# A change to a kernel

A Trainium2 kernel in raw Bass. Each change is traced through the code before it is run; then its result is given, and at the end why.

## The inputs

From the reference program:

~~~python
kernel_name = 'mk_recurrent_d2_jaxref_r8_69b37c'
~~~

The reference program's inputs, by name, type and shape:

~~~text
L0_attn_x: float32 [8, 512, 128]
L0_attn_Wq: float32 [128, 128]
L0_attn_bq: float32 [128]
L0_attn_Wk: float32 [128, 128]
L0_attn_bk: float32 [128]
L0_attn_Wv: float32 [128, 128]
L0_attn_bv: float32 [128]
L0_ffn_gate: float32 [128, 8]
L0_ffn_W1: float32 [8, 128, 256]
L0_ffn_b1: float32 [8, 256]
L0_ffn_W2: float32 [8, 256, 128]
L0_ffn_b2: float32 [8, 128]
L1_attn_norm_w: float32 [128]
L1_attn_in_proj_w: float32 [512, 128]
L1_attn_conv_w: float32 [256, 4]
L1_attn_conv_b: float32 [256]
L1_attn_x_proj_w: float32 [40, 256]
L1_attn_dt_proj_w: float32 [256, 8]
L1_attn_dt_proj_b: float32 [256]
L1_attn_A_log: float32 [256, 16]
L1_attn_D: float32 [256]
L1_attn_out_proj_w: float32 [128, 256]
L1_ffn_centroids: float32 [8, 128]
L1_ffn_gamma: float32 [8, 128]
L1_ffn_beta: float32 [8, 128]
L1_ffn_W1: float32 [8, 512, 128]
L1_ffn_b1: float32 [8, 512]
L1_ffn_W2: float32 [8, 128, 512]
L1_ffn_b2: float32 [8, 128]
~~~

## The kernel

This version passes the check below. Parts that the changes do not touch are left out, as marked.

~~~python
from contextlib import ExitStack
import numpy as np
import concourse.bass as bass
from concourse import mybir
F32 = mybir.dt.float32
BF16 = mybir.dt.bfloat16
I32, U32 = mybir.dt.int32, mybir.dt.uint32
ALU = mybir.AluOpType
ACT = mybir.ActivationFunctionType
AX = mybir.AxisListType
NB, T, D = 8, 512, 128
NT = T // 128
E = 8
H0, H1 = 256, 512
NCH = E * H0 // 128
ST = (T - E) // 128 + E
NG = -(-ST // 4)
HC = H1 // 128
DI, NS, TAPS, RANK = 256, 16, 4, 8
NH = DI // 128
STEPS = NS * NH
EPS = 1e-5
PAIRED = 1 + (NB - 3) // 2 * 2
PER = NCH // E
BANKS = 4
BANKS_OF = {"A": (0, 1), "F": (0, 1), "C": (1, 2, 3), "H": (2, 3)}
DECAYS = 4
STATES = 4
def chunk_steps():
    out = []
    for c in range(NCH + PER):
        if c < NCH:
            out.append(("h", c))
        if c >= PER and (c + 1) % PER == 0:
            out.append(("m", c // PER - 1))
    return out
# ... lines 37 to 53 left out
def group_tiles(k):
    return range(4 * k, min(4 * k + 4, ST))
def each(name, n):
    return [(name, i) for i in range(n)]
PLAN = [
# ... lines 59 to 71 left out
    ("A", 0.2180, 0.8074, chunk_steps()),
# ... lines 73 to 87 left out
    ("F", 0.0000, 0.8000, tile_steps()),
# ... lines 89 to 93 left out
LATER = {"pe": {}, "act": {("H", "sc"): 1, ("H", "hT"): 1, ("F", "silu"): 2}, "dve": {("A", "o"): 1, ("F", "silu"): 2, ("C", "op"): 1, ("A", "gl"): 1, ("A", "ln0"): -1, ("C", "y"): -2}, "pool": {("C", "op"): 2, ("H", "ln1"): 1}}
PLACES = [(max(0.0, start + (end - start) * k / len(steps)), g, s) for g, start, end, steps in PLAN for k, s in enumerate(steps)]
PLACES.sort(key=lambda x: x[0])
ORDER = [(g, s) for _, g, s in PLACES]
H_FIRST = 0.300
RAMP = [(g, s) for _, g, s in sorted(PLACES, key=lambda x: x[0] - H_FIRST * (x[1] == "H"))]
def order_of(it):
    return RAMP if it.reg is None and it.plus < 0 else ORDER
assert ORDER.index(("A", ("gT", 0))) < ORDER.index(("A", ("s", NT - 1)))
NO_BANK = {("A", k) for k in ("xin", "ln0", "gate", "silu")} | {
    ("H", k) for k in ("keep", "fetch", "ln1", "u", "ln", "du", "put")} | {("C", "xr"), ("C", "y")} | {
    ("F", k) for k in ("w", "ld", "st", "get", "ft", "silu")}
AHEAD = {"A": 2, "H": 1, "F": 0, "C": -1}
def groups_of(it):
    return "".join(g for g in "AHFC" if 0 <= it + AHEAD[g] < NB)
def slots(groups, engine):
    late = LATER[engine]
    out = [[] for _ in range(STEPS)]
    for t, g, s in PLACES:
        if g in groups:
            out[max(0, min(STEPS - 1, int(t * STEPS) + late.get((g, s[0]), 0)))].append((g, s))
    return out
JOBS = {g: [s for gg, s in ORDER if gg == g and (g, s[0]) not in NO_BANK] for g in "AHFC"}
BANK = {}
TURN = dict.fromkeys(BANKS_OF.values(), 0)
for _g, _s in ORDER:
    if (_g, _s[0]) not in NO_BANK:
        BANK[_g, _s] = BANKS_OF[_g][TURN[BANKS_OF[_g]] % len(BANKS_OF[_g])]
        TURN[BANKS_OF[_g]] += 1
IN_BANK = {g: [[s for s in JOBS[g] if BANK[g, s] == k] for k in range(BANKS)] for g in "AHFC"}
LINKS = {("dve", "A"): 32, ("dve", "H"): 48, ("pool", "A"): 2, ("pool", "H"): 8}
class Batch:
    def __init__(self, eng, reg, plus, products=None):
        self.eng, self.reg, self.plus = eng, reg, plus
        self.products = {1: reg} if products is None else products
    def __add__(self, n):
        return Batch(self.eng, self.reg, self.plus + n, self.products)
    def of(self, k, more=0):
        if self.reg is None:
            return self.plus * k + more
        if k not in self.products:
            self.products[k] = self.eng.snap(self.reg * k)
        return self.products[k] + (self.plus * k + more)
    def is_(self, n):
        return self.reg is None and self.plus == n
CONSTS = {
    "ident": np.eye(128, dtype=np.float32),
    "rowsel": np.tile(np.eye(32, dtype=np.float32), (3, 1)),
    "before": np.triu(np.ones((128, 128), np.float32), 1),
    "full": np.tile(np.arange(4, dtype=np.float32) * 128, (128, 1)),
    "tile_no": np.arange(ST, dtype=np.float32)[None],
    "first": np.tile(np.arange(E, 0, -1, dtype=np.float32), (128, NT, 1)).reshape(128, NT * E),
}
def build(nc, ins, out, xs_dram, ys_dram, kept_dram):
    nc.disable_value_cache = True
    ctx = ExitStack()
    with ctx:
        def sb(name, shape, dt=F32):
            return ctx.enter_context(nc.sbuf_tensor(name, shape, dt))
        def sem(name):
            return ctx.enter_context(nc.semaphore(name))
# ... lines 155 to 157 left out
        W = {"b1r": hs[0:96, 0], "b2r": hs[0:96, 1, 0:D], "before": hs[:, 1, D:D + 128]}
        betaM = hsT[:].rearrange("p a b -> p (a b)")[:, 0:E * 96]
# ... lines 160 to 162 left out
        sel_b = sb("sel_b", [96, 32], BF16)
        ident_b = sb("ident_b", [128, 128], BF16)
        mask_b = sb("mask_b", [128, 128], BF16)
# ... lines 166 to 169 left out
        ident = W["ident"]
        b1p = sb("b1p", [96, H1], BF16)
        b2p = sb("b2p", [96, D], BF16)
        before_b = sb("before_b", [128, 128], BF16)
# ... lines 174 to 197 left out
        gm = sb("gm", [128, NT])
        gr = sb("gr", [128, NT])
        gt = sb("gt", [128, NT, E])
        gp = sb("gp", [128, NT, E])
        eq = sb("eq", [128, NT, E])
        oh1 = sb("oh1", [128, NT, E])
# ... lines 204 to 238 left out
        diagD = sb("diagD", [128, 128])
        y1 = sb("y1", [128, T])
        dA = sb("dA", [128, DECAYS, T])
        st = sb("st", [128, STATES, T])
        Cs = sb("Cs", [128, 2, T])
        work = [ctx.enter_context(nc.psum_tensor(f"work{k}", [128, T], F32)) for k in range(BANKS)]
        b_row = [ctx.enter_context(nc.psum_tensor(f"b_row{k}", [128, T], F32)) for k in range(2)]
        dbu0 = ctx.enter_context(nc.psum_tensor("dbu0", [128, T], F32))
        yacc = ctx.enter_context(nc.psum_tensor("yacc", [128, T], F32))
        loads = {k: sem("load_" + k) for k in ("small", "ffn0", "mamba", "ffn1")}
# ... lines 249 to 251 left out
        prep_act, prep_pe, prep_dve, prep_own, prep_memset = (sem("prep_" + k) for k in ("act", "pe", "dve", "own", "memset"))
        sig = {n: sem(n) for n in (
            "x_in", "stats", "mean0", "rstd0", "xn0", "smax", "g_in", "g_exp", "gates", "gT", "hot",
            "siluA_e", "acc", "x1", "mean1", "rstd1", "xn1", "ht", "cv", "pos", "put", "go", "sp_go", "kept", "xr", "xs_ld", "w_ld0", "w_ld1", "xs_zero", "ys_out0", "ys_out1", "got", "ec", "ez", "bc_hi", "bc3",
            "ab", "e_out", "e_one", "sp", "du0", "du1", "a_exp", "alpha", "r0", "r1", "siluF_e",
            "g1", "B_in", "dA", "dBu", "scan", "P", "y_sum0", "y_sum1", "y0", "y1", "yo", "opx", "s1", "ot", "out")}
        ys_out = (sig["ys_out0"], sig["ys_out1"])
        w_ld = (sig["w_ld0"], sig["w_ld1"])
        def stores_of(half):
            return len(range(half, NG, 2))
        def weights_of(half):
            return len(range(half, ST, 2))
        def since(eng, semaphore, value):
            if not isinstance(value, int) or value > 0:
                eng.wait_ge(semaphore, value)
        def filled(eng, g, step, b):
            eng.wait_ge(ready[g], b.of(len(JOBS[g]), JOBS[g].index(step) + 1))
        def emptied(eng, g, step, b):
            k = BANK[g, step]
            eng.wait_ge(free[g][k], b.of(len(IN_BANK[g][k]), IN_BANK[g][k].index(step) + 1))
        def bank_free(eng, g, step, it, groups):
            k = BANK[g, step]
            def jobs_of(present):
                return [(gg, s) for gg, s in order_of(it) if gg in present and BANK.get((gg, s)) == k]
            run = jobs_of(groups)
            at = run.index((g, step))
            if at:
                gg, s = run[at - 1]
                emptied(eng, gg, s, it + AHEAD[gg])
            else:
                before = jobs_of(groups_of(it.plus - 1) if it.reg is None else "AHF")
                if before:
                    gg, s = before[-1]
                    emptied(eng, gg, s, it + (AHEAD[gg] - 1))
        def row_of(n):
            return sel_b[:, n:n + 1].broadcast_to([96, 128])
        def bank(g, step):
            return work[BANK[g, step]]
        def tiles(ap):
            return ap.rearrange("p (i d) -> p i d", i=NT)
        class Link:
            def __init__(self, eng, who, g, b):
                self.eng, self.key, self.b, self.n = eng, (who, g), b, 0
            def __call__(self, ins):
                self.n += 1
                assert self.n <= LINKS[self.key], self.key
                ins.then_inc(chain[self.key], 1)
                self.eng.wait_ge(chain[self.key], self.b.of(LINKS[self.key], self.n))
            def end(self):
                if self.n < LINKS[self.key]:
                    self.eng.sem_inc(chain[self.key], LINKS[self.key] - self.n)
        def run(eng, body, after_first=None, before_scan=None):
            const = Batch(eng, None, 0)
            for it in range(-2, 1):
                body(const + it, it % 2, groups_of(it))
                if it == -2 and after_first:
                    after_first()
                if it == -1 and before_scan:
                    before_scan()
            with eng.Fori(1, PAIRED, 2) as reg:
                it = Batch(eng, reg, 0)
                body(it, 1, "AHFC")
                body(it + 1, 0, "AHFC")
            for it in range(PAIRED, NB + 1):
                body(const + it, it % 2, groups_of(it))
        block = ctx.enter_context(nc.Block())
        LOADS = {"small": ["ident", "rowsel", "first", "before", "full", "tile_no", "wqT", "wkT", "wvT", "bq", "bk", "bv", "gate"],
                 "ffn0": ["w1a", "b1a", "w2a", "b2a"],
                 "mamba": ["norm_w", "winT", "conv_w", "conv_b", "xpBC", "dtpT", "dtb", "alog", "dskip",
                           "woutT"],
                 "ffn1": ["centT", "gammaT", "betaT", "w1f", "b1r", "w2f", "b2r"]}
        @block.sync
        def _(sp):
            def load_x(b):
                n = b.of(1)
                if b.reg is not None:
                    n = nc.s_assert_within(n, 3, NB - 1, skip_runtime_bounds_check_because="the loop ends before the last batch")
                sp.dma_start(x_in[:], ins["x"][0][n].rearrange("(i p) d -> p i d", p=128)
                             ).then_inc(sig["x_in"], 16)
            def body(it, par, groups):
                for k in {1, 16, 16 * NG, 16 * NT, len(JOBS["F"])} | {len(x) for x in IN_BANK["F"]}:
                    it.of(k)
                for g, step in order_of(it):
                    name, k = step
                    if g == "F" and g in groups:
                        b = it
                        tiles_k = min(4, ST - 4 * k)
                        if name == "w":
                            if k == 0:
                                sp.wait_ge(sig["pos"], b.of(1, 1))
                                if b.is_(0):
                                    sp.wait_ge(prep_dve, 4)
                            if k >= 2:
                                filled(sp, g, ("h", k - 2), b)
# ... lines 346 to 394 left out
            for part, names in LOADS.items():
                for name in names:
                    sp.dma_start(W[name][96:96 + RANK] if name == "dtpT" else W[name][:], ins[name][0]).then_inc(loads[part], 16)
            sp.wait_ge(prep_dve, 1)
            for k in range(NG):
                n = min(4, ST - 4 * k)
                sp.dma_start(xs_dram[4 * k:4 * k + n].rearrange("i p d -> p i d"), fe[:, 0:n]).then_inc(sig["xs_zero"], 16)
            run(sp, body)
            sp.wait_ge(sig["out"], 16 * NB)
        @block.tensor
        def _(pe):
            mm = nc.tensor.matmul
            pe.wait_ge(loads["small"], 16 * len(LOADS["small"]))
            pe.wait_ge(prep_dve, 1)
            def a_step(g, step, it, par, groups):
                b = it + AHEAD[g]
                name, i = step
# ... lines 412 to 429 left out
                                  start=True, stop=True)
                elif name == "s":
                    if i == 0:
                        emptied(pe, g, ("q", 0), b)
                        emptied(pe, g, ("k", 0), b)
                    mm(w[:], qT[:, i * 128:(i + 1) * 128], kT, start=True, stop=False)
                    last = mm(w[:, i * 128:(i + 1) * 128], ident_b[:], mask_b[:], start=False, stop=True)
# ... lines 437 to 530 left out
            def f_step(step, it, par, groups):
# ... lines 532 to 567 left out
                elif name == "c":
                    if i == 0:
                        pe.wait_ge(sig["bc3"], b.of(1, 1))
                    mm(w[:], row_of(NS + i), bc3[:, par], start=True, stop=True).then_inc(ready[g], 1)
            def spread(n, b, par):
                if n == 0:
                    pe.wait_ge(sig["bc3"], b.of(1, 1))
                since(pe, sig["scan"], b.of(STEPS, NH * (n - 1)))
                mm(b_row[n % 2][:], row_of(n), bc3[:, par], start=True, stop=True).then_inc(sig["B_in"], 1)
            def add_state(n, b, par):
                s = NH * n
                if n == 0:
                    since(pe, sig["yo"], b.of(1))
                    mm(yacc[:], diagD[:], u[:, par, 0], start=True, stop=False)
                pe.wait_ge(sig["P"], b.of(STEPS, s + 1))
                mm(yacc[:], ident[:], st[:, s % STATES], start=False, stop=(n == NS - 1)).then_inc(sig["y_sum0"], 1)
            def project(it, groups):
                b, par = it + -1, 1 - f_par[0]
                bank_free(pe, "C", ("op", 0), it, groups)
                pe.wait_ge(sig["yo"], b.of(1, 1))
                for t in range(NT):
                    for h in range(NH):
                        last = mm(bank("C", ("op", 0))[:, t * 128:(t + 1) * 128], du[:, par, h, t * 128:(t + 1) * 128],
                                  W["woutT"][:, h * 128:(h + 1) * 128], start=(h == 0), stop=(h == NH - 1))
                last.then_inc(ready["C"], 1)
            def do(g, step, it, par, groups):
                if g in "AH":
                    a_step(g, step, it, 1 - par, groups)
                elif g == "F":
                    f_step(step, it, par, groups)
                elif step[0] == "op":
                    project(it, groups)
            def body(it, par, groups):
                f_par[0] = par
                if "F" not in groups:
                    if "C" in groups:
                        add_state(NS - 1, it + -1, 1 - par)
                    for g, step in order_of(it):
                        if g in groups:
                            do(g, step, it, par, groups)
                    return
                if it.is_(0):
                    spread(0, it, par)
                deal = slots(groups, "pe")
                for s in range(STEPS):
                    n, h = divmod(s, NH)
                    if h == 0:
                        if n + 1 < NS:
                            spread(n + 1, it, par)
                        if n:
                            add_state(n - 1, it, par)
                        elif "C" in groups:
                            add_state(NS - 1, it + -1, 1 - par)
                    for g, step in deal[s]:
                        do(g, step, it, par, groups)
                if "H" in groups:
                    spread(0, it + 1, 1 - par)
            def beta_products():
                pe.wait_ge(loads["ffn1"], 16 * len(LOADS["ffn1"]))
                pe.wait_ge(prep_dve, 3)
                for e in range(E):
                    last = mm(yacc[0:96], betaM[:, e * 96:(e + 1) * 96], W["w1f"][:, e * H1:(e + 1) * H1],
                              start=(e == 0), stop=(e == E - 1))
                last.then_inc(prep_pe, 1)
            def weights_wait():
                pe.wait_ge(prep_dve, 4)
            run(pe, body, beta_products, weights_wait)
        @block.scalar
        def _(act):
            def go(out, in_, func, **k):
                return nc.scalar.activation(out, in_, func, **k)
            def a_step(g, step, b, par):
# ... lines 640 to 655 left out
                elif name == "gl":
                    act.wait_ge(sig["g_in"], b.of(1, 1))
                    go(gp[:], gt[:], ACT.Exp).then_inc(sig["g_exp"], 1)
                elif name == "q":
                    filled(act, g, step, b)
# ... lines 661 to 744 left out
            def decay(s, b, par):
                n, h = divmod(s, NH)
                if n == 0:
                    act.wait_ge(sig["du%d" % h], b.of(1, 1))
                since(act, sig["scan"], b.of(STEPS, s - DECAYS + 1))
                go(dA[:, s % DECAYS], delta[:, par, h], ACT.Exp, scale=Aneg[:, h * NS + n:h * NS + n + 1]
                   ).then_inc(sig["dA"], 1)
            def do(g, step, it, par):
                if g in "AH":
                    a_step(g, step, it + AHEAD[g], 1 - par)
                elif g == "F":
                    f_step(step, it, par)
            def body(it, par, groups):
                if "F" in groups:
                    if it.is_(0):
                        decay(0, it, par)
                        decay(1, it, par)
                    deal = slots(groups, "act")
                    for s in range(STEPS):
                        if s + 2 < STEPS:
                            decay(s + 2, it, par)
                        elif "H" in groups:
                            decay(s + 2 - STEPS, it + 1, 1 - par)
                        for g, step in deal[s]:
                            do(g, step, it, par)
                else:
                    for g, step in order_of(it):
                        if g in groups:
                            do(g, step, it, par)
            def decay_rates():
                act.wait_ge(loads["mamba"], 16 * len(LOADS["mamba"]))
                go(Aneg[:], W["alog"][:], ACT.Exp).then_inc(prep_act, 1)
            def prepare():
                act.wait_ge(prep_dve, 5)
            act.wait_ge(loads["small"], 16 * len(LOADS["small"]))
            go(bqs[:], W["bq"][:], ACT.Copy, scale=1.0 / D)
            run(act, body, decay_rates, prepare)
        @block.vector
        def _(dve):
            V = nc.vector
            lk = {}
            def spread8(ap):
                return ap.unsqueeze(2).broadcast_to([128, NT, E])
            def moments(g, x, signal):
                for t in range(NT):
                    last = V.bn_stats(stats[:, t], x[:, t])
                lk[g](last)
                dve.sem_inc(sig["stats"], 1)
                for t in range(NT):
                    last = V.bn_aggr(mv[:, t], stats[:, t])
                last.then_inc(sig[signal], 1)
            def first_max(g, p, m, e, hot):
                lk[g](V.tensor_reduce(m[:], p[:], AX.X, ALU.max))
                lk[g](V.tensor_tensor(e[:], p[:], spread8(m[:]), ALU.is_equal))
                lk[g](V.tensor_tensor(e[:], e[:], tiles8(W["first"]), ALU.mult))
                lk[g](V.tensor_reduce(gr[:], e[:], AX.X, ALU.max))
                lk[g](V.tensor_tensor(hot[:], e[:], spread8(gr[:]), ALU.is_equal))
            def tiles8(t):
                return t[:].rearrange("p (i e) -> p i e", e=E)
            def split_rest(g, step, b, dst, head, signal):
                w = bank(g, step)
                dve.wait_ge(sig[head], b.of(1, 1))
                lk[g](V.tensor_tensor(w[0:96], w[0:96], dst, ALU.subtract))
                V.tensor_copy(dst[32:64], w[32:64])
                lk[g](V.tensor_copy(midp[64:96], w[64:96]))
                V.tensor_tensor(dst[64:96], w[64:96], midp[64:96], ALU.subtract).then_inc(sig[signal], 1)
                dve.wait_ge(sig[signal], b.of(1, 1))
                dve.sem_inc(free[g][BANK[g, step]], 1)
            def a_step(g, step, b, par):
# ... lines 814 to 828 left out
                elif name == "s":
                    filled(dve, g, step, b)
                    V.tensor_reduce(nmax[:, i:i + 1], w[:], AX.X, ALU.max, negate=True).then_inc(sig["smax"], 1)
                elif name == "gl":
                    filled(dve, g, step, b)
                    wl = w[:, 0:NT * E].rearrange("p (i e) -> p i e", e=E)
                    lk[g](V.tensor_reduce(gm[:], wl, AX.X, ALU.max))
                    V.tensor_tensor(gt[:], wl, spread8(gm[:]), ALU.subtract).then_inc(sig["g_in"], 1)
                    dve.wait_ge(sig["g_in"], b.of(1, 1))
                    dve.sem_inc(fr, 1)
                elif name == "gate":
                    dve.wait_ge(sig["g_exp"], b.of(1, 1))
                    emptied(dve, g, ("gl", 0), b)
                    lk[g](V.tensor_reduce(gm[:], gp[:], AX.X, ALU.add))
                    lk[g](V.reciprocal(gr[:], gm[:]))
                    lk[g](V.tensor_tensor(gp[:], gp[:], spread8(gr[:]), ALU.mult))
                    first_max(g, gp, gm, eq, oh1)
                    lk[g](V.scalar_tensor_tensor(gt[:], oh1[:], -4.0, gp[:], ALU.mult, ALU.add))
                    first_max(g, gt, gm, eq, oh2)
                    lk[g](V.tensor_tensor(oh1[:], oh1[:], oh2[:], ALU.add))
                    lk[g](V.tensor_tensor(gp[:], gp[:], oh1[:], ALU.mult))
# ... lines 850 to 852 left out
                    since(dve, ready[g], b.of(len(JOBS[g]), JOBS[g].index(("gT", 0)) + 1 - len(JOBS[g])))
                    V.tensor_tensor(gates[:], gp[:], spread8(gr[:]), ALU.mult).then_inc(sig["gates"], 1)
                elif name == "m":
                    if i == 0:
# ... lines 857 to 896 left out
                    lk[g](V.tensor_scalar(cv[:, i], w[:], cw[:, k:k + 1], W["conv_b"][:, i:i + 1], ALU.mult, ALU.add))
# ... lines 898 to 947 left out
            def f_step(step, b, par):
                g = "F"
                name, i = step
                if name == "ft":
                    dve.wait_ge(sig["r0"], b.of(1, 1))
                    V.tensor_tensor(fe[:], fe[:], xn1_tok[:, par], ALU.add).then_inc(sig["r1"], 1)
                    dve.wait_ge(sig["r1"], b.of(1, 1))
                elif name == "silu":
                    dve.wait_ge(sig["siluF_e"], b.of(1, 1))
                    V.scalar_tensor_tensor(g1[:], g1[:], 1.0, fe[:], ALU.add, ALU.mult).then_inc(sig["g1"], 1)
            def scan_input(s, b, par):
                n, h = divmod(s, NH)
                if n == 0:
                    dve.wait_ge(sig["du%d" % h], b.of(1, 1))
                if h == 0:
                    dve.wait_ge(sig["B_in"], b.of(NS, n + 1))
                    since(dve, sig["scan"], b.of(STEPS, s - NH + 1))
                else:
                    dve.wait_ge(sig["dBu"], b.of(STEPS, s))
                V.tensor_tensor((dbu0, b_row[n % 2])[h][:], b_row[n % 2][:], du[:, par, h], ALU.mult).then_inc(sig["dBu"], 1)
            def scan(s, b):
                n, h = divmod(s, NH)
                dve.wait_ge(sig["dA"], b.of(STEPS, s + 1))
                dve.wait_ge(sig["dBu"], b.of(STEPS, s + 1))
                since(dve, sig["y_sum%d" % h], b.of(NS, n - STATES // NH + 1))
                V.tensor_tensor_scan(st[:, s % STATES], dA[:, s % DECAYS], (dbu0, b_row[n % 2])[h][:], 0.0,
                                     ALU.mult, ALU.add).then_inc(sig["scan"], 1)
            def c_step(step, b, par):
                if step[0] == "y":
                    dve.wait_ge(sig["y_sum0"], b.of(NS, NS))
                    V.tensor_tensor(du[:, par, 0], yacc[:], zg[:, par, 0], ALU.mult).then_inc(sig["y0"], 1)
                    dve.wait_ge(sig["y_sum1"], b.of(NS, NS))
                    dve.wait_ge(sig["y0"], b.of(1, 1))
                    V.scalar_tensor_tensor(yacc[:], u[:, par, 1], W["dskip"][:, 1:2], y1[:], ALU.mult, ALU.add
                                           ).then_inc(sig["y1"], 1)
                    dve.wait_ge(sig["y1"], b.of(1, 1))
                    V.tensor_tensor(du[:, par, 1], yacc[:], zg[:, par, 1], ALU.mult).then_inc(sig["yo"], 1)
                elif step[0] == "op":
                    filled(dve, "C", step, b)
                    since(dve, sig["out"], b.of(16))
                    r = tiles(bank("C", step)[:])
                    V.tensor_tensor(r, r, xn1_tok[:, par], ALU.add).then_inc(sig["opx"], 1)
                    dve.wait_ge(sig["opx"], b.of(1, 1))
                    dve.wait_ge(sig["g1"], b.of(1, 1))
                    V.scalar_tensor_tensor(ot[:], r, 0.5, g1[:], ALU.mult, ALU.mult).then_inc(sig["s1"], 1)
                    dve.wait_ge(sig["s1"], b.of(1, 1))
                    dve.sem_inc(free["C"][BANK["C", step]], 1)
            def do(g, step, it, par, groups):
                if g in "AH":
                    a_step(g, step, it + AHEAD[g], 1 - par)
                elif g == "F":
                    f_step(step, it, par)
                else:
                    c_step(step, it + -1, 1 - par)
            def body(it, par, groups):
                for g in "AH":
                    lk[g] = Link(dve, "dve", g, it + AHEAD[g])
                if "F" in groups:
                    deal = slots(groups, "dve")
                    scan_input(0, it, par)
                    for s in range(STEPS):
                        if s + 1 < STEPS:
                            scan_input(s + 1, it, par)
                        scan(s, it)
                        for g, step in deal[s]:
                            do(g, step, it, par, groups)
                else:
                    for g, step in order_of(it):
                        if g in groups:
                            do(g, step, it, par, groups)
                for g in "AH":
                    if g in groups:
                        lk[g].end()
            def prepare():
                def own(ins):
                    own.n += 1
                    ins.then_inc(prep_own, 1)
                    dve.wait_ge(prep_own, own.n)
                own.n = 0
                def split(raw, parts, n):
                    own(V.tensor_copy(parts[:], raw))
                    own(V.tensor_tensor(raw, raw, parts[:], ALU.subtract))
                    V.tensor_copy(parts[32:64], raw[32:64])
                    own(V.tensor_copy(midp[64:96, 0:n], raw[64:96]))
                    own(V.tensor_tensor(parts[64:96], raw[64:96], midp[64:96, 0:n], ALU.subtract))
                dve.wait_ge(prep_pe, 1)
                for e in range(E):
                    V.tensor_scalar(W["w1f"][:, e * H1:(e + 1) * H1], W["w1f"][:, e * H1:(e + 1) * H1],
                                    W["gammaT"][:, e:e + 1], None, ALU.mult)
                own(V.tensor_tensor(W["b1r"], yacc[0:96], W["b1r"], ALU.add))
                split(W["b1r"], b1p, H1)
                split(W["b2r"], b2p, D)
                dve.sem_inc(prep_dve, 1)
                dve.wait_ge(prep_act, 1)
                V.tensor_scalar(Aneg[:], Aneg[:], -1.0, None, ALU.mult).then_inc(prep_dve, 1)
            def after_first():
                dve.wait_ge(loads["mamba"], 16 * len(LOADS["mamba"]))
                V.tensor_scalar(diagD[:], ident[:], W["dskip"][:, 0:1], None, ALU.mult)
                V.tensor_scalar(W["woutT"][:], W["woutT"][:], 0.5, None, ALU.mult)
                V.tensor_scalar(W["conv_w"][:], W["conv_w"][:], 0.5, None, ALU.mult)
                V.tensor_scalar(W["conv_b"][:], W["conv_b"][:], 0.5, None, ALU.mult)
                V.tensor_scalar(W["winT"][:], W["winT"][:], W["norm_w"][:], None, ALU.mult).then_inc(prep_dve, 1)
                dve.wait_ge(loads["ffn1"], 16 * len(LOADS["ffn1"]))
                V.memset(betaM, 0.0).then_inc(prep_memset, 1)
                dve.wait_ge(prep_memset, 1)
                for k in range(3):
                    for e in range(E):
                        c = e * 96 + 32 * k + e
                        last = V.tensor_copy(betaM[:, c:c + 1], W["betaT"][:, e:e + 1])
                last.then_inc(prep_dve, 1)
            V.memset(neghalf[:], -0.5)
            V.memset(eps[:], EPS)
            V.memset(fe[:], 0.0)
            V.memset(ones_b[:], 1.0)
            V.memset(ones8[:], 1.0)
            dve.wait_ge(loads["small"], 16 * len(LOADS["small"]))
            V.tensor_copy(sel_b[:], W["rowsel"][:])
            V.tensor_copy(ident_b[:], ident[:])
            V.tensor_copy(before_b[:], W["before"])
            V.tensor_scalar(mask_b[:], ident[:], -(2.0 ** 126), None, ALU.mult).then_inc(prep_dve, 1)
            run(dve, body, after_first, prepare)
        @block.gpsimd
        def _(pool):
            G = nc.gpsimd
            lk = {}
            def a_step(g, step, b, par):
                name, i = step
                if name in ("ln0", "ln1"):
                    k = name[2]
                    pool.wait_ge(sig["mean" + k], b.of(1, 1))
                    lk[g](G.tensor_tensor(ve[:], mv[:, :, 1], eps[:], ALU.add))
                    last = G.tensor_tensor(rstd[:], ve[:], neghalf[:], ALU.pow)
                    if name == "ln0":
                        last.then_inc(sig["rstd0"], 1)
                    else:
                        lk[g](last)
                        lk[g](G.tensor_tensor(q2[:], rstd[:], rstd[:], ALU.mult))
                        lk[g](G.tensor_tensor(q2[:], q2[:], mv[:, :, 1], ALU.mult))
                        lk[g](G.tensor_tensor(q2[:], q2[:], eps[:], ALU.add))
                        G.tensor_tensor(rstd2[:], q2[:], neghalf[:], ALU.pow).then_inc(sig["rstd1"], 1)
                elif name == "put":
                    if i == 0:
                        pool.wait_ge(sig["pos"], b.of(1, 1))
                        if b.is_(0):
                            pool.wait_ge(sig["xs_zero"], 16 * NG)
                        since(pool, sig["xs_ld"], b.of(16 * NG))
                        pool.sem_inc(sig["go"], 1)
                    G.indirect_dma_start(xs_dram.rearrange("i p d -> (i p) d"),
                                         bass.IndirectOffsetOnAxis(pos[:, par, i:i + 1], 0),
                                         xn1_tok[:, par, i], None).then_inc(sig["put"], 16)
            def f_step(step, b, par):
                g = "F"
                name, i = step
                if name == "get":
                    if i == 0:
                        for k in range(2):
                            pool.wait_ge(ys_out[k], b.of(16 * stores_of(k), 16 * stores_of(k)))
                        since(pool, sig["g1"], b.of(1))
                        pool.sem_inc(sig["go"], 1)
                    G.indirect_dma_start(fe[:, i], None, ys_dram.rearrange("i p d -> (i p) d"),
                                         bass.IndirectOffsetOnAxis(pos[:, par, i:i + 1], 0)).then_inc(sig["got"], 16)
            def times_c(s, b):
                n, h = divmod(s, NH)
                if h == 0:
                    emptied(pool, "F", ("c", n), b)
                pool.wait_ge(sig["scan"], b.of(STEPS, s + 1))
                if (n, h) == (0, 1):
                    since(pool, sig["yo"], b.of(1))
                    G.tensor_tensor(y1[:], st[:, s % STATES], Cs[:, n % 2], ALU.mult).then_inc(sig["P"], 1)
                else:
                    G.tensor_tensor(st[:, s % STATES], st[:, s % STATES], Cs[:, n % 2], ALU.mult).then_inc(sig["P"], 1)
            def add_state(n, b):
                s = NH * n + 1
                pool.wait_ge(sig["P"], b.of(STEPS, s + 1))
                if n:
                    pool.wait_ge(sig["y_sum1"], b.of(NS, n))
                    G.tensor_tensor(y1[:], y1[:], st[:, s % STATES], ALU.add).then_inc(sig["y_sum1"], 1)
                else:
                    pool.sem_inc(sig["y_sum1"], 1)
            def do(g, step, it, par):
                if g in "AH":
                    a_step(g, step, it + AHEAD[g], 1 - par)
                elif g == "F":
                    f_step(step, it, par)
                elif step[0] == "op":
                    b = it + -1
                    pool.wait_ge(sig["s1"], b.of(1, 1))
                    pool.wait_ge(sig["xr"], b.of(16, 16))
                    G.tensor_tensor(ot[:], ot[:], xr[:], ALU.add).then_inc(sig["ot"], 1)
            def body(it, par, groups):
                for g in "AH":
                    lk[g] = Link(pool, "pool", g, it + AHEAD[g])
                if "F" in groups:
                    deal = slots(groups, "pool")
                    for s in range(STEPS):
                        if s:
                            times_c(s - 1, it)
                        if s > NH and s % NH == 1:
                            add_state(s // NH - 1, it)
                        for g, step in deal[s]:
                            do(g, step, it, par)
                    times_c(STEPS - 1, it)
                    add_state(NS - 1, it)
                else:
                    for g, step in order_of(it):
                        if g in groups:
                            do(g, step, it, par)
                for g in "AH":
                    if g in groups:
                        lk[g].end()
            run(pool, body)
def layouts(i):
    def halves(a):
        return a.reshape(NH, 128, -1).transpose(1, 0, 2).reshape(128, -1)
    def three(a):
        return np.concatenate([a, np.zeros((32 - E, a.shape[1]), a.dtype)] * 3, 0)
# ... lines 1164 to 1191 left out
def kernel(**inputs):
# ... lines 1193 to 1196 left out
    for name, a in layouts({k: np.asarray(v) for k, v in inputs.items()}).items():
        a = np.ascontiguousarray(a)
        arrays[f"in_{name}_dram"] = a
        t = nc.dram_tensor(f"in_{name}_dram", a.shape, mybir.dt.from_np(a.dtype), kind="ExternalInput")
        ins[name] = (t.ap(), list(a.shape))
    out = nc.dram_tensor("out_dram", (NB, T, D), F32, kind="ExternalOutput").ap()
    xs_dram, ys_dram = (nc.dram_tensor(n, (ST, 128, D), F32, kind="Internal").ap() for n in ("xs_dram", "ys_dram"))
    kept_dram = nc.dram_tensor("kept_dram", (2, T, D), F32, kind="Internal").ap()
# ... lines 1205 to 1208 left out
~~~

## The check

Each version is built for the chip and then run in the instruction-level simulator with its race detector on. The run must end, and the outputs must be finite and agree with the reference within bounds. A version can fail by a data race, a semaphore race, a deadlock, NaN or inf, wrong values, a read of memory that it has not written, or a refusal by the build. The simulator fills memory that was never written with NaN and refuses most reads of bytes that still belong to an earlier tile. The race detector takes semaphore waits and drains, with what follows from them, as order. Queue order serves between TensorE's matmuls and transposes, except in the row-tile case below; on another engine it does not order a compute instruction's write after an earlier compute instruction's read, whatever the distance. It also counts as data races, when nothing orders them, two engines on one PSUM bank and 32-partition quadrant, reads included; two matmuls from different row tiles of one tiling mode into one bank and quadrant; and two Pool instructions in which different Q7 cores both read or both write the same 16 partitions, the cores being counted from each operand's start partition. A wait on an engine's compute instruction covers its earlier compute instructions. Most reads of SBUF or PSUM bytes last written under another tensor's name are refused, padding included.

## Change 1, to the kernel above

~~~diff
--- before.py
+++ after.py
@@ -25,7 +25,9 @@
 BANKS = 4
 BANKS_OF = {"A": (0, 1), "F": (0, 1), "C": (1, 2, 3), "H": (2, 3)}
 DECAYS = 4
-STATES = 4
+STATES = ((0, 1, 2) * 5 + (1,), (3, 4) * (NS // 2))
+def user_before(n, h):
+    return max(m for m in range(n - NS, n) if STATES[h][m] == STATES[h][n])
 def chunk_steps():
     out = []
     for c in range(NCH + PER):
@@ -120,6 +122,8 @@
     if (_g, _s[0]) not in NO_BANK:
         BANK[_g, _s] = BANKS_OF[_g][TURN[BANKS_OF[_g]] % len(BANKS_OF[_g])]
         TURN[BANKS_OF[_g]] += 1
+SPARE = 3
+assert BANK["C", ("op", 0)] != SPARE and not any(BANK["F", x] == SPARE for x in JOBS["F"])
 IN_BANK = {g: [[s for s in JOBS[g] if BANK[g, s] == k] for k in range(BANKS)] for g in "AHFC"}
 LINKS = {("dve", "A"): 32, ("dve", "H"): 48, ("pool", "A"): 2, ("pool", "H"): 8}
 class Batch:
@@ -239,7 +243,7 @@
         diagD = sb("diagD", [128, 128])
         y1 = sb("y1", [128, T])
         dA = sb("dA", [128, DECAYS, T])
-        st = sb("st", [128, STATES, T])
+        st = sb("st", [128, 1 + max(STATES[-1]), T])
         Cs = sb("Cs", [128, 2, T])
         work = [ctx.enter_context(nc.psum_tensor(f"work{k}", [128, T], F32)) for k in range(BANKS)]
         b_row = [ctx.enter_context(nc.psum_tensor(f"b_row{k}", [128, T], F32)) for k in range(2)]
@@ -283,6 +287,9 @@
                 if before:
                     gg, s = before[-1]
                     emptied(eng, gg, s, it + (AHEAD[gg] - 1))
+        def state(s):
+            n, h = divmod(s, NH)
+            return st[:, STATES[h][n]]
         def row_of(n):
             return sel_b[:, n:n + 1].broadcast_to([96, 128])
         def bank(g, step):
@@ -300,12 +307,10 @@
             def end(self):
                 if self.n < LINKS[self.key]:
                     self.eng.sem_inc(chain[self.key], LINKS[self.key] - self.n)
-        def run(eng, body, after_first=None, before_scan=None):
+        def run(eng, body, before_scan=None):
             const = Batch(eng, None, 0)
             for it in range(-2, 1):
                 body(const + it, it % 2, groups_of(it))
-                if it == -2 and after_first:
-                    after_first()
                 if it == -1 and before_scan:
                     before_scan()
             with eng.Fori(1, PAIRED, 2) as reg:
@@ -317,9 +322,9 @@
         block = ctx.enter_context(nc.Block())
         LOADS = {"small": ["ident", "rowsel", "first", "before", "full", "tile_no", "wqT", "wkT", "wvT", "bq", "bk", "bv", "gate"],
                  "ffn0": ["w1a", "b1a", "w2a", "b2a"],
-                 "mamba": ["norm_w", "winT", "conv_w", "conv_b", "xpBC", "dtpT", "dtb", "alog", "dskip",
+                 "mamba": ["betaT", "gammaT", "norm_w", "winT", "conv_w", "conv_b", "xpBC", "dtpT", "dtb", "alog", "dskip",
                            "woutT"],
-                 "ffn1": ["centT", "gammaT", "betaT", "w1f", "b1r", "w2f", "b2r"]}
+                 "ffn1": ["centT", "w1f", "b1r", "w2f", "b2r"]}
         @block.sync
         def _(sp):
             def load_x(b):
@@ -405,7 +410,6 @@
         def _(pe):
             mm = nc.tensor.matmul
             pe.wait_ge(loads["small"], 16 * len(LOADS["small"]))
-            pe.wait_ge(prep_dve, 1)
             def a_step(g, step, it, par, groups):
                 b = it + AHEAD[g]
                 name, i = step
@@ -430,6 +434,8 @@
                                   start=True, stop=True)
                 elif name == "s":
                     if i == 0:
+                        if b.is_(0):
+                            pe.wait_ge(prep_dve, 1)
                         emptied(pe, g, ("q", 0), b)
                         emptied(pe, g, ("k", 0), b)
                     mm(w[:], qT[:, i * 128:(i + 1) * 128], kT, start=True, stop=False)
@@ -580,7 +586,13 @@
                     since(pe, sig["yo"], b.of(1))
                     mm(yacc[:], diagD[:], u[:, par, 0], start=True, stop=False)
                 pe.wait_ge(sig["P"], b.of(STEPS, s + 1))
-                mm(yacc[:], ident[:], st[:, s % STATES], start=False, stop=(n == NS - 1)).then_inc(sig["y_sum0"], 1)
+                mm(yacc[:], ident[:], state(s), start=False, stop=(n == NS - 1)).then_inc(sig["y_sum0"], 1)
+            def add_second(n, b):
+                s = NH * n + 1
+                if n == 0:
+                    emptied(pe, "H", IN_BANK["H"][SPARE][-1], b)
+                pe.wait_ge(sig["P"], b.of(STEPS, s + 1))
+                mm(work[SPARE][:], ident[:], state(s), start=(n == 0), stop=(n == NS - 1)).then_inc(sig["y_sum1"], 1)
             def project(it, groups):
                 b, par = it + -1, 1 - f_par[0]
                 bank_free(pe, "C", ("op", 0), it, groups)
@@ -602,7 +614,11 @@
                 if "F" not in groups:
                     if "C" in groups:
                         add_state(NS - 1, it + -1, 1 - par)
+                        if it.is_(NB):
+                            add_second(NS - 1, it + -1)
                     for g, step in order_of(it):
+                        if it.is_(-2) and (g, step) in early:
+                            early[g, step]()
                         if g in groups:
                             do(g, step, it, par, groups)
                     return
@@ -614,10 +630,14 @@
                     if h == 0:
                         if n + 1 < NS:
                             spread(n + 1, it, par)
-                        if n:
-                            add_state(n - 1, it, par)
-                        elif "C" in groups:
+                        if 2 <= n < NS - 1:
+                            add_state(n - 2, it, par)
+                        elif n == 0 and "C" in groups:
                             add_state(NS - 1, it + -1, 1 - par)
+                    elif n >= NS - 2:
+                        add_state(n - 1, it, par)
+                    if h and n and it.is_(NB - 1):
+                        add_second(n - 1, it)
                     for g, step in deal[s]:
                         do(g, step, it, par, groups)
                 if "H" in groups:
@@ -631,7 +651,8 @@
                 last.then_inc(prep_pe, 1)
             def weights_wait():
                 pe.wait_ge(prep_dve, 4)
-            run(pe, body, beta_products, weights_wait)
+            early = {("A", ("o", 0)): beta_products}
+            run(pe, body, weights_wait)
         @block.scalar
         def _(act):
             def go(out, in_, func, **k):
@@ -769,6 +790,8 @@
                             do(g, step, it, par)
                 else:
                     for g, step in order_of(it):
+                        if it.is_(-2) and (g, step) in early:
+                            early[g, step]()
                         if g in groups:
                             do(g, step, it, par)
             def decay_rates():
@@ -778,7 +801,8 @@
                 act.wait_ge(prep_dve, 5)
             act.wait_ge(loads["small"], 16 * len(LOADS["small"]))
             go(bqs[:], W["bq"][:], ACT.Copy, scale=1.0 / D)
-            run(act, body, decay_rates, prepare)
+            early = {("A", ("o", 0)): decay_rates}
+            run(act, body, prepare)
         @block.vector
         def _(dve):
             V = nc.vector
@@ -839,11 +863,10 @@
                 elif name == "gate":
                     dve.wait_ge(sig["g_exp"], b.of(1, 1))
                     emptied(dve, g, ("gl", 0), b)
-                    lk[g](V.tensor_reduce(gm[:], gp[:], AX.X, ALU.add))
-                    lk[g](V.reciprocal(gr[:], gm[:]))
-                    lk[g](V.tensor_tensor(gp[:], gp[:], spread8(gr[:]), ALU.mult))
-                    first_max(g, gp, gm, eq, oh1)
-                    lk[g](V.scalar_tensor_tensor(gt[:], oh1[:], -4.0, gp[:], ALU.mult, ALU.add))
+                    lk[g](V.scalar_tensor_tensor(eq[:], gt[:], 0.0, tiles8(W["first"]), ALU.is_equal, ALU.mult))
+                    lk[g](V.tensor_reduce(gr[:], eq[:], AX.X, ALU.max))
+                    lk[g](V.tensor_tensor(oh1[:], eq[:], spread8(gr[:]), ALU.is_equal))
+                    lk[g](V.scalar_tensor_tensor(gt[:], oh1[:], -3.0e38, gt[:], ALU.mult, ALU.add))
                     first_max(g, gt, gm, eq, oh2)
                     lk[g](V.tensor_tensor(oh1[:], oh1[:], oh2[:], ALU.add))
                     lk[g](V.tensor_tensor(gp[:], gp[:], oh1[:], ALU.mult))
@@ -969,8 +992,8 @@
                 n, h = divmod(s, NH)
                 dve.wait_ge(sig["dA"], b.of(STEPS, s + 1))
                 dve.wait_ge(sig["dBu"], b.of(STEPS, s + 1))
-                since(dve, sig["y_sum%d" % h], b.of(NS, n - STATES // NH + 1))
-                V.tensor_tensor_scan(st[:, s % STATES], dA[:, s % DECAYS], (dbu0, b_row[n % 2])[h][:], 0.0,
+                since(dve, sig["y_sum%d" % h], b.of(NS, user_before(n, h) + 1))
+                V.tensor_tensor_scan(state(s), dA[:, s % DECAYS], (dbu0, b_row[n % 2])[h][:], 0.0,
                                      ALU.mult, ALU.add).then_inc(sig["scan"], 1)
             def c_step(step, b, par):
                 if step[0] == "y":
@@ -978,7 +1001,8 @@
                     V.tensor_tensor(du[:, par, 0], yacc[:], zg[:, par, 0], ALU.mult).then_inc(sig["y0"], 1)
                     dve.wait_ge(sig["y_sum1"], b.of(NS, NS))
                     dve.wait_ge(sig["y0"], b.of(1, 1))
-                    V.scalar_tensor_tensor(yacc[:], u[:, par, 1], W["dskip"][:, 1:2], y1[:], ALU.mult, ALU.add
+                    second = work[SPARE] if b.is_(NB - 1) else y1
+                    V.scalar_tensor_tensor(yacc[:], u[:, par, 1], W["dskip"][:, 1:2], second[:], ALU.mult, ALU.add
                                            ).then_inc(sig["y1"], 1)
                     dve.wait_ge(sig["y1"], b.of(1, 1))
                     V.tensor_tensor(du[:, par, 1], yacc[:], zg[:, par, 1], ALU.mult).then_inc(sig["yo"], 1)
@@ -1013,6 +1037,8 @@
                             do(g, step, it, par, groups)
                 else:
                     for g, step in order_of(it):
+                        if it.is_(-2) and (g, step) in early:
+                            early[g, step]()
                         if g in groups:
                             do(g, step, it, par, groups)
                 for g in "AH":
@@ -1040,15 +1066,20 @@
                 dve.sem_inc(prep_dve, 1)
                 dve.wait_ge(prep_act, 1)
                 V.tensor_scalar(Aneg[:], Aneg[:], -1.0, None, ALU.mult).then_inc(prep_dve, 1)
-            def after_first():
+            def constants():
+                dve.wait_ge(loads["small"], 16 * len(LOADS["small"]))
+                V.tensor_copy(sel_b[:], W["rowsel"][:])
+                V.tensor_copy(ident_b[:], ident[:])
+                V.tensor_copy(before_b[:], W["before"])
+                V.tensor_scalar(mask_b[:], ident[:], -(2.0 ** 126), None, ALU.mult).then_inc(prep_dve, 1)
+            def mamba_weights():
                 dve.wait_ge(loads["mamba"], 16 * len(LOADS["mamba"]))
                 V.tensor_scalar(diagD[:], ident[:], W["dskip"][:, 0:1], None, ALU.mult)
                 V.tensor_scalar(W["woutT"][:], W["woutT"][:], 0.5, None, ALU.mult)
                 V.tensor_scalar(W["conv_w"][:], W["conv_w"][:], 0.5, None, ALU.mult)
                 V.tensor_scalar(W["conv_b"][:], W["conv_b"][:], 0.5, None, ALU.mult)
                 V.tensor_scalar(W["winT"][:], W["winT"][:], W["norm_w"][:], None, ALU.mult).then_inc(prep_dve, 1)
-                dve.wait_ge(loads["ffn1"], 16 * len(LOADS["ffn1"]))
-                V.memset(betaM, 0.0).then_inc(prep_memset, 1)
+            def beta_columns():
                 dve.wait_ge(prep_memset, 1)
                 for k in range(3):
                     for e in range(E):
@@ -1060,12 +1091,10 @@
             V.memset(fe[:], 0.0)
             V.memset(ones_b[:], 1.0)
             V.memset(ones8[:], 1.0)
-            dve.wait_ge(loads["small"], 16 * len(LOADS["small"]))
-            V.tensor_copy(sel_b[:], W["rowsel"][:])
-            V.tensor_copy(ident_b[:], ident[:])
-            V.tensor_copy(before_b[:], W["before"])
-            V.tensor_scalar(mask_b[:], ident[:], -(2.0 ** 126), None, ALU.mult).then_inc(prep_dve, 1)
-            run(dve, body, after_first, prepare)
+            V.memset(betaM, 0.0).then_inc(prep_memset, 1)
+            early = {("A", ("gl", 0)): constants, ("A", ("v", 0)): mamba_weights, ("A", ("o", 0)): beta_columns,
+                     ("A", ("m", 1)): prepare}
+            run(dve, body)
         @block.gpsimd
         def _(pool):
             G = nc.gpsimd
@@ -1111,17 +1140,17 @@
                 if h == 0:
                     emptied(pool, "F", ("c", n), b)
                 pool.wait_ge(sig["scan"], b.of(STEPS, s + 1))
-                if (n, h) == (0, 1):
+                if (n, h) == (0, 1) and not b.is_(NB - 1):
                     since(pool, sig["yo"], b.of(1))
-                    G.tensor_tensor(y1[:], st[:, s % STATES], Cs[:, n % 2], ALU.mult).then_inc(sig["P"], 1)
+                    G.tensor_tensor(y1[:], state(s), Cs[:, n % 2], ALU.mult).then_inc(sig["P"], 1)
                 else:
-                    G.tensor_tensor(st[:, s % STATES], st[:, s % STATES], Cs[:, n % 2], ALU.mult).then_inc(sig["P"], 1)
+                    G.tensor_tensor(state(s), state(s), Cs[:, n % 2], ALU.mult).then_inc(sig["P"], 1)
             def add_state(n, b):
                 s = NH * n + 1
                 pool.wait_ge(sig["P"], b.of(STEPS, s + 1))
                 if n:
                     pool.wait_ge(sig["y_sum1"], b.of(NS, n))
-                    G.tensor_tensor(y1[:], y1[:], st[:, s % STATES], ALU.add).then_inc(sig["y_sum1"], 1)
+                    G.tensor_tensor(y1[:], y1[:], state(s), ALU.add).then_inc(sig["y_sum1"], 1)
                 else:
                     pool.sem_inc(sig["y_sum1"], 1)
             def do(g, step, it, par):
@@ -1142,12 +1171,13 @@
                     for s in range(STEPS):
                         if s:
                             times_c(s - 1, it)
-                        if s > NH and s % NH == 1:
+                        if s > NH and s % NH == 1 and not it.is_(NB - 1):
                             add_state(s // NH - 1, it)
                         for g, step in deal[s]:
                             do(g, step, it, par)
                     times_c(STEPS - 1, it)
-                    add_state(NS - 1, it)
+                    if not it.is_(NB - 1):
+                        add_state(NS - 1, it)
                 else:
                     for g, step in order_of(it):
                         if g in groups:
~~~

### Trace

1. The diff, hunk by hunk.
 - `STATES`, `user_before`: the h=0 state slots become 0, 1, 2 rotating, ending in 1; the h=1 slots become 3, 4.
 - `SPARE = 3` and its assert: PSUM `work[3]`.
 - `st`: [128, 5, T], 2 KiB per partition more. `state(s)` replaces `s % STATES`.
 - `run` loses `after_first`; `betaT` and `gammaT` move to the "mamba" loads.
 - PE: the wait for `prep_dve` 1 moves to ("s", 0) of batch 0; `add_second` is new; the `add_state` slots move; `beta_products` moves to ("o", 0) of it=-2.
 - ACT: `decay_rates` moves to ("o", 0).
 - DVE: the gate arithmetic changes; the scan waits change; step y reads `work[SPARE]` for the last batch; constants, mamba weights, beta columns and `prepare` move into it=-2.
 - Pool: batch 7 skips y1 and `add_state`.

2. Slot values for h=0: n=0..14 give n%3 and n=15 gives 1. `user_before(0,0)`: slots at -1, -2, -3, -4 are 1, 2, 1, 0, so -4 and the wait is 16b-3. n=1: -1, wait 16b. n=2: -2, wait 16b-1. n=3: 0, wait 16b+1. n=14: 11, wait 16b+12. n=15: 13, wait 16b+14. Each wait is the count reached when the last reader of that slot finishes. For h=1: n=0 waits 16b-1, n=1 waits 16b, n=2 waits 16b+1, which equals the old n-2+1. For b=0 the non-positive integers are skipped by `since`.

3. Does PE still add every n once, in order? At h=0, n=2..14 add 0..12. At n=14,h=1 it adds 13; at n=15,h=1 it adds 14. Number 15 is added at n=0 of the next trip, or in the branch without F at it=8. That makes 16 `y_sum0` increments per batch.

4. Can the later additions deadlock? Scan 2n needs `add_state(n-3)`, at PE slot 2n-2. Scan 30 needs `add_state(13)` at PE slot 29, which waits for P >= 27, hence scan 26. PE has by then passed `spread(15)` (scans 0..27) and the dealt steps through slot 28; DVE has dealt through slot 29 before scan 30. `scan_input(2n+2)`, issued on DVE at slot 2n+1, already needed `spread(n+1)` at PE slot 2n, the same slack of one slot. No tighter cycle appears. `add_state(0)` at slot 4 waits for `yo` of the previous batch; scan 6 is the first to need it, later than before (scan 4).

5. `add_second`, batch 7. PAIRED = 1 + 5//2*2 = 5, so `Fori` covers it=1..4 and it=5..8 are constants; `is_(7)` and `is_(8)` work. At it=7, slots 3,5,...,31 add 0..14; at it=8, `add_second(15)` follows `add_state(15)`. The total is 16 `y_sum1` increments, reaching 128.

6. Who else holds `work[3]`? C's tuple (1,2,3) has one banked job, at turn 0, so bank 1; F uses (0,1). H alone uses bank 3. H's batch 7 ran at it=6, and the groups at it=7 are F and C. `emptied(pe, "H", IN_BANK["H"][SPARE][-1], b)` waits for the full count of eight batches. The first matmul has start=True and the output is one whole 2 KiB bank; the PSUM page of the Trainium skill says start clears the written bits of that bank, and no other group opens there.

7. Semaphore race on `y_sum1`, now raised by two engines? Pool's 112th increment comes from `add_state(15)` of batch 6. PE's 113th follows P >= 226, raised by a later Pool instruction, and a wait covers that engine's earlier ones. Waits of 111 and 112 can therefore be met only by Pool's increments. Step y for b=6 waits for 112 and reads y1, since `b.is_(7)` is false. DVE scan 5 of batch 7 waits for 113, PE slot 3; the general distance is two slots, looser than step 4's. This closes.

8. Step y for b=7 at it=8: DVE waits for `y_sum0` 128 and `y_sum1` 128. `scalar_tensor_tensor` has u in SBUF and `work[3]` in PSUM, one PSUM tensor input, and writes `yacc` in fp32, all legal. PE has finished `yacc` by then. Pool at (0,1) writes `state(1)` in place, and PE reads it under P >= 226. Slot 3 is rewritten at n=2 after 113.

9. Gate arithmetic. `gt` = logit minus its own maximum, so the top entry is exactly 0. `eq` = (gt==0)*first, its max picks the first maximum, and `oh1` is one-hot. Adding -3.0e38 removes it, finite in fp32. `first_max` on the rest gives `oh2`. ACT has read `gt` before `g_exp`. `gp` is now not normalised; `gr` holds an index after `first_max`, so lines 850-852 must rebuild it before `gates`. Those lines are left out; if they take a reciprocal of the selected sum, the scale cancels. Links fall by two, and `end` adds the remainder. The reuse of `gr` is covered by the first link's wait.

10. Preparation order. `prep_dve` must go 1 constants, 2 mamba, 3 beta, 4 and 5 prepare. The triggers are gl, v, o, m1. `chunk_steps` gives h0..h3, m0, h4, h5, m1, so m1 lies in the part starting at 0.218. The places of gl, v, s and o are in left-out lines; the printed assert only puts gT before the last s. If gl precedes v and ("s", 0), v precedes o and o precedes m1, the order holds.

11. Data of the moved parts. `beta_columns` reads betaT after DVE's mamba wait and after `prep_memset`. PE waits for ffn1 and `prep_dve` 3, writes `yacc`, and raises `prep_pe`; DVE `prepare` waits on that, so w1f, b1r and b2r are landed by transitivity, with gammaT in mamba. PE and DVE walk the same RAMP, so neither waits on a later step of the other provided o precedes m1. `yacc` is next written at it=0, behind `weights_wait` 4. Aneg: `prep_act` 1, then the negation gives 5, as ACT expects. The early memset of betaM touches hsT; F starts at it=0, and the other aliases are left out.

12. Removed waits. DVE no longer waits for "small" at the start; its evacuations follow PE, which waits for "small". PE reads ident_b and mask_b in s, after the new wait. Whether an earlier A step uses ident_b is in lines 412-429, left out.

13. SP still has `sp.wait_ge(prep_dve, 1)` before `run(sp, body)`, while constants now come after DVE's statistics of `x_in`. Would batch 0's load sit behind that wait? If `load_x` for batch 0 is only in the body, DVE waits for `x_in` and SP for `prep_dve`, a deadlock. The call is in lines 346-394, left out, and may stand before the loads. The bound `3` fits both b = it+2 in the loop and an early load of batch 0. Printed lines do not settle it.

14. The `early` closures are assigned before `run` is called, and the positional arguments of `run` fit its new signature. `st` grows by 2 KiB; the total cannot be formed.

15. Weighing: no printed line gives a fault. The riskiest new access is DVE reading `work[3]` in the last y, closed by `y_sum1` 128 from `add_second(15)`. The remaining risk is the SP wait in step 13 (deadlock), then the hidden order of gl, v, s. The forecast is a pass.

Verdict before the run: it passes the check (chance of passing: 75 in 100).

### Result

The version passed the check.

## Why change 1 passed

A near version failed with a data race:

~~~text
RaceCondition: Single-core race (core 0)
WRITE(st) without proper synchronization with prior op READ(st) which is PE instruction #707, but this WRITE is only synchronized with PE instructions through #704.
Prior Instruction I-3506 :  PE Matmult wait:S[P]>=R[PE_tmp_3503] out=[dt.float32@yacc_set:[[512, 128], [1, 512]]] in=[dt.float32@st_set:[[2560, 128], [1, 512]], dt.float32@w_ident_set:[[128, 128], [1, 128]]] start_tensor_calc=False stop_tensor_calc=True tile_size=(128, 128) tile_position=(0, 0)  update:S[y_sum0]++1
[cut]
~~~

From that version to this one (the hunks that bear on the fault; 3 others are left out):

~~~diff
--- before.py
+++ after.py
@@ -26,5 +26,7 @@
 BANKS_OF = {"A": (0, 1), "F": (0, 1), "C": (1, 2, 3), "H": (2, 3)}
 DECAYS = 4
-STATES = (3, 2)
+STATES = ((0, 1, 2) * 5 + (1,), (3, 4) * (NS // 2))
+def user_before(n, h):
+    return max(m for m in range(n - NS, n) if STATES[h][m] == STATES[h][n])
 def chunk_steps():
     out = []
@@ -288,5 +290,5 @@
         def state(s):
             n, h = divmod(s, NH)
-            return st[:, sum(STATES[:h]) + n % STATES[h]]
+            return st[:, STATES[h][n]]
         def row_of(n):
             return sel_b[:, n:n + 1].broadcast_to([96, 128])
@@ -991,5 +993,5 @@
                 dve.wait_ge(sig["dA"], b.of(STEPS, s + 1))
                 dve.wait_ge(sig["dBu"], b.of(STEPS, s + 1))
-                since(dve, sig["y_sum%d" % h], b.of(NS, n - STATES[h] + 1))
+                since(dve, sig["y_sum%d" % h], b.of(NS, user_before(n, h) + 1))
                 V.tensor_tensor_scan(state(s), dA[:, s % DECAYS], (dbu0, b_row[n % 2])[h][:], 0.0,
                                      ALU.mult, ALU.add).then_inc(sig["scan"], 1)
~~~

The easiest place to break is the batch boundary of the h=0 states: 16 values of n rotate over three slots, and 16 is not a multiple of 3.

The near version had `STATES = (3, 2)`, `n % STATES[h]` and a wait of `b.of(NS, n - STATES[h] + 1)`. There n=15 uses slot 0, and so does n=0 of the next batch. The scan at n=0 waited for `y_sum0` 16b-2, which covers additions only through n=13, while the slot's last reader was n=15.

The message fits: its prior operation is a PE Matmult reading `st`, into `yacc`, with `stop_tensor_calc=True`, which the code sets only at `n == NS - 1`. The WRITE was synchronized only through #704, the reader being #707.

In the passing version `(0, 1, 2) * 5 + (1,)` moves n=15 to slot 1, and `user_before` derives each wait from the table. Then n=0 waits for 16b-3, its last user being n=12, and n=1 waits for 16b, which covers n=15. The h=1 slots alternate 3, 4; 16 is even, so nothing shifts at the boundary.

The deciding rule is the stated check's: a write by one engine needs a semaphore wait that covers another engine's earlier read of its bytes.

On a chip. No chip run of this version is shown, and a pass in the simulator leaves that open.

The trace in hindsight. The forecast was right. Step 2 decided it: it computes the wait across the batch boundary for n=0, 1 and 2, and those waits recount correctly. Step 9 is false in "Links fall by two": nine links go (three, five in `first_max`, one) and four come, so they fall by five; `end` still adds the remainder. The pass settles, for the simulator, the doubt of step 13 about SP's `prep_dve` wait, the order of gl, v, s and o in step 10, and the hidden lines behind steps 9, 11 and 12. Those five steps rested partly on left-out lines.

To carry over. When a buffer ring is resized, check whether the steps per batch are a multiple of its length; if not, find each slot's true last user across the batch boundary and compare the wait with that count.
